# A change to a kernel

A Trainium2 kernel in raw Bass. Each change is traced through the code before it is run; then its result is given, and at the end why.

## The inputs

From the reference program:

~~~python
kernel_name = 'mk_perceiver_d2_seqx_r2_3d34b5'
~~~

The reference program's inputs, by name, type and shape:

~~~text
x: float32 [8, 64, 512]
ctx_1024: float32 [8, 1601, 512]
L0_xattn_q_w: float32 [512, 512]
L0_xattn_q_b: float32 [512]
L0_xattn_k_w: float32 [512, 512]
L0_xattn_k_b: float32 [512]
L0_xattn_v_w: float32 [512, 512]
L0_xattn_v_b: float32 [512]
L0_xattn_o_w: float32 [512, 512]
L0_xattn_o_b: float32 [512]
L0_attn_Wq: float32 [512, 1024]
L0_attn_Wk: float32 [512, 1024]
L0_attn_Wv: float32 [512, 1024]
L0_attn_Wo: float32 [1024, 512]
L0_attn_bo: float32 [512]
L0_ffn_w_gate: float32 [1408, 512]
L0_ffn_w_up: float32 [1408, 512]
L0_ffn_w_down: float32 [512, 1408]
L1_xattn_Wq: float32 [512, 512]
L1_xattn_bq: float32 [512]
L1_xattn_Wk: float32 [512, 512]
L1_xattn_bk: float32 [512]
L1_xattn_Wv: float32 [512, 512]
L1_xattn_bv: float32 [512]
L1_xattn_Wo: float32 [512, 512]
L1_xattn_bo: float32 [512]
L1_xattn_rel_k_table: float32 [65, 32]
L1_xattn_rel_v_table: float32 [65, 32]
L1_attn_ln1_g: float32 [512]
L1_attn_ln1_b: float32 [512]
L1_attn_ln2_g: float32 [512]
L1_attn_ln2_b: float32 [512]
L1_attn_time_decay: float32 [512]
L1_attn_time_first: float32 [512]
L1_attn_time_mix_k: float32 [512]
L1_attn_time_mix_v: float32 [512]
L1_attn_time_mix_r: float32 [512]
L1_attn_att_Wk: float32 [512, 512]
L1_attn_att_Wv: float32 [512, 512]
L1_attn_att_Wr: float32 [512, 512]
L1_attn_att_Wo: float32 [512, 512]
L1_attn_cm_k: float32 [512]
L1_attn_cm_r: float32 [512]
L1_attn_ffn_Wk: float32 [2048, 512]
L1_attn_ffn_Wr: float32 [512, 512]
L1_attn_ffn_Wv: float32 [512, 2048]
L1_ffn_Win: float32 [512, 64]
L1_ffn_bin_: float32 [64]
L1_ffn_W1: float32 [64, 16]
L1_ffn_b1: float32 [64, 16]
L1_ffn_W2: float32 [64, 16]
L1_ffn_b2: float32 [64]
L1_ffn_Wout: float32 [64, 512]
L1_ffn_bout: float32 [512]
~~~

## The kernel

This version passes the check below. Parts that the changes do not touch are left out, as marked.

~~~python
from contextlib import ExitStack
import numpy as np
import concourse.bass as bass
from concourse import mybir
from concourse.alu_op_type import AluOpType as ALU
ACT = mybir.ActivationFunctionType
AX = mybir.AxisListType
F32 = mybir.dt.float32
F32R = mybir.dt.float32r
U32 = mybir.dt.uint32
P = 128
B, SQ, D = 8, 64, 512
SK = 1601
TOK = B * SQ
NT = TOK // P
KC = D // P
NH = 16
# ... lines 18 to 40 left out
    def tensor(self, name, shape, dt=F32):
        t = self.nc.alloc_sbuf_tensor_at(name, shape, dt, offset=self.at)
        self.placed[name] = (self.at, shape)
        self.at += -(-4 * int(np.prod(shape[1:])) // 32) * 32
        return t
# ... lines 46 to 79 left out
    def tensor(self, pe, t, bank, src, ident):
        pe.wait_ge(self.tile_ready, t + 1)
        for c in range(KC):
            last = self.nc.tensor.transpose(bank[:, c * P:(c + 1) * P], src[:, t, c * P:(c + 1) * P], ident)
        last.then_inc(self.transposed, 1)
# ... lines 85 to 87 left out
def linear_to_tokens(nc, bank, xt, t, w, n0, n1, chunks=KC):
    for c in range(chunks):
        last = nc.tensor.matmul(bank[:, 0:n1 - n0], xt[:, c, t * P:(t + 1) * P], w[:, c, n0:n1],
                                start=(c == 0), stop=(c == chunks - 1))
    return last
def linear_to_features(nc, bank, w, g, xt, chunks=KC):
    for c in range(chunks):
        last = nc.tensor.matmul(bank, w[:, c, g * P:(g + 1) * P], xt[:, c, :], start=(c == 0), stop=(c == chunks - 1))
    return last
class Queries:
    def __init__(self, nc, s, turned, ready):
        self.nc, self.s, self.turned, self.ready = nc, s, turned, ready
    def scalar(self, act, t):
        act.wait_ge(self.turned, t + 1)
        for h in range(4):
            rows = slice(32 * h, 32 * h + 32)
            for b in range(2):
                self.nc.scalar.copy(self.s.BQ[rows, h // 2:HP:2, 2 * t + b, (h % 2) * SQ:(h % 2 + 1) * SQ],
                                    self.s.bank(4 + t)[rows, :].rearrange("p (g b q) -> p g b q", g=KC, b=2)[:, :, b, :]).then_inc(self.ready, 1)
    def tensor(self, pe, t):
        pe.wait_ge(self.ready, 8 * (t + 1))
def local_projections(nc, sem, s):
    with ExitStack() as ctx:
# ... lines 111 to 125 left out
        S = {n: sem("b1_" + n) for n in "x_hi x_lo k_hi k_lo v_hi v_lo q_hi q_lo xt_hi xt_lo".split()}
# ... lines 127 to 132 left out
        bank = s.bank
# ... lines 134 to 142 left out
        queries = Queries(nc, s, qt_ps, sem("bq0_in"))
        block = ctx.enter_context(nc.Block())
        @block.sync
        def _(sp):
            sp.dma_start(kvx[:], s.dram["ctx64"]).then_inc(l_ctx, 16)
            sp.dma_start(w0k[:], s.dram["w0k"]).then_inc(l_wk, 16)
            sp.dma_start(s.X[:], s.dram["x"]).then_inc(l_x, 16)
# ... lines 150 to 153 left out
            sp.dma_start(s.mask[:], s.dram["mask"]).then_inc(l_const, 16)
# ... lines 155 to 159 left out
        def _(pe):
# ... lines 161 to 174 left out
            def project(dst, x_hi, x_lo, n, t):
                return split_product(nc, dst, ((lambda c: x_hi[:, c, tile(t)], lambda c: x_lo[:, c, tile(t)]),
                                               (lambda c: hi[n][:, c, :], lambda c: lo[n][:, c, :])))
            pe.wait_ge(S["v_lo"], KC)
            for t in range(NT):
                project(bank(4 + t), hi["x"], lo["x"], "v", t).then_inc(kv_ps, 1)
# ... lines 181 to 185 left out
            for t in range(NT):
                pe.wait_ge(S["xt_lo"], t + 1)
                pe.wait_ge(kv_out, NT + t + 1)
                project(bank(4 + t), xt_hi, s.xt_lo, "q", t).then_inc(q_ps, 1)
# ... lines 190 to 192 left out
                for g in range(KC):
                    last = nc.tensor.transpose(bank(t)[:, g * P:(g + 1) * P], rk[:, t, g * P:(g + 1) * P], s.ident[:])
                last.then_inc(kt_ps, 1)
            for t in range(NT):
                pe.wait_ge(q_roped, t + 1)
                for g in range(KC):
                    last = nc.tensor.transpose(bank(4 + t)[:, g * P:(g + 1) * P], rq[:, t, g * P:(g + 1) * P], s.ident[:])
                last.then_inc(qt_ps, 1)
        @block.scalar
        def _(act):
            for n, loaded in (("x", l_ctx), ("k", l_wk), ("v", l_wv), ("q", l_wq)):
                act.wait_ge(loaded, 16)
                for c in range(KC):
                    nc.scalar.copy(hi[n][:, c], whole[n][:, c]).then_inc(S[n + "_hi"], 1)
            for t in range(NT):
                act.wait_ge(nm.transposed, t + 1)
                nc.scalar.copy(xt_hi[:, :, t * P:(t + 1) * P], bank(t).rearrange("p (c n) -> p c n", c=KC)).then_inc(S["xt_hi"], 1)
            for t in range(NT):
                act.wait_ge(kt_ps, t + 1)
                nc.scalar.copy(s.KT[:, 0:KC, t * P:(t + 1) * P],
                               bank(t).rearrange("p (g n) -> p g n", g=KC)).then_inc(kq_in, 1)
            act.wait_ge(bq_zero, 1)
            queries.scalar(act, 0)
        @block.gpsimd
        def _(pool):
            ch = Chain(pool, pl)
            ch.link(nc.gpsimd.memset(s.half[:], -0.5))
            nc.gpsimd.memset(s.BQ[:], 0.0).then_inc(bq_zero, 1)
            for t in range(NT):
                nm.pool(pool, t)
            pool.wait_ge(l_const, 16 * 7)
            for t in range(NT):
                pool.wait_ge(kv_out, t + 1)
                rotate(nc.gpsimd, ch, yk, rk, tk, t).then_inc(k_roped, 1)
                pool.wait_ge(k_roped, t + 1)
        @block.vector
        def _(dve):
            ch = Chain(dve, dv)
            def rest(n):
                for c in range(KC):
                    dve.wait_ge(S[n + "_hi"], c + 1)
                    nc.vector.tensor_tensor(lo[n][:, c], whole[n][:, c], hi[n][:, c].bitcast(F32), ALU.subtract).then_inc(S[n + "_lo"], 1)
            rest("x"), rest("k")
            dve.wait_ge(l_x, 16)
            nm.vector(dve, ch, s.X, s.XN)
            rest("v")
            dve.wait_ge(l_kb, 16)
            for t in range(NT):
                dve.wait_ge(kv_ps, t + 1)
                nc.vector.tensor_tensor(yk[:, t, :], bank(t), s.bias["kb"][:], ALU.add).then_inc(kv_out, 1)
            rest("q")
            dve.wait_ge(l_const, 16 * 7)
            for t in range(NT):
                dve.wait_ge(kv_ps, NT + t + 1)
                nc.vector.tensor_tensor(s.V[:, t, 0:D], bank(4 + t), s.bias["vb"][:], ALU.add).then_inc(kv_out, 1)
            for t in range(NT):
                dve.wait_ge(S["xt_hi"], t + 1)
                nc.vector.tensor_tensor(s.xt_lo[:, :, t * P:(t + 1) * P], bank(t).rearrange("p (c n) -> p c n", c=KC),
                                        xt_hi[:, :, t * P:(t + 1) * P].bitcast(F32), ALU.subtract).then_inc(S["xt_lo"], 1)
            for t in range(NT):
                dve.wait_ge(q_ps, t + 1)
                nc.vector.tensor_tensor(yq[:, t, :], bank(4 + t), s.bias["qb"][:], ALU.add).then_inc(q_out, 1)
                dve.wait_ge(q_out, t + 1)
                rotate(nc.vector, ch, yq, rq, tq, t).then_inc(q_roped, 1)
                dve.wait_ge(q_roped, t + 1)
    return queries
def small_attention(nc, sem, s, name, dh, scale, mask, w_out, out_bias, prefetch, at, nm, pt_at=None, beside=None, queries=None):
    with ExitStack() as ctx:
        m = Region(nc, at)
        sb = lambda n, shape: m.tensor(name + n, shape)
        per = P // dh
        groups = NH // per
        pairs_in_group = per // 2
        sc = s.XN[:].rearrange("p a n -> p (a n)").rearrange("p (t b h k) -> p t b h k", t=2, b=2, h=HP)
        pr = s.XT[:].rearrange("p a n -> p (a n)").rearrange("p (t h b k) -> p t h b k", t=2, h=HP, b=2)
        pT = (Region(nc, pt_at) if pt_at else m).tensor(name + "pT", [P, 2, HP, P])
        oT = sb("oT", [P, groups, TOK])
        mx, sm = sb("mx", [P, 2, 2, HP]), sb("sm", [P, 2, 2, HP])
        assert m.at <= nc.sbuf_usable_end
        s_ps, s_free, shifted, exped, p_ready = (sem(name + n) for n in ("s_ps", "s_free", "shifted", "exped", "p_ready"))
# ... lines 273 to 278 stand in the diff
            for n, dst, src in prefetch:
                sp.dma_start(dst, src).then_inc(s.loaded[n], 16)
        @block.tensor
        def _(pe):
# ... lines 283 to 293 stand in the diff
            def values(t):
                pe.wait_ge(p_ready, t + 1)
                if t >= 1:
                    pe.wait_ge(pt_out, t)
                for hp in range(HP):
                    last = nc.tensor.transpose(bank(2 + hp // 4)[:, hp % 4 * P:(hp % 4 + 1) * P],
                                               pr[:, t % 2, hp, :, :].rearrange("p b k -> p (b k)"), s.ident[:])
                last.then_inc(pt_ps, 1)
            def context(t):
                pe.wait_ge(pt_out, t + 1)
                if t >= 1:
                    pe.wait_ge(o_out, t)
                for b in range(2):
                    for h in range(NH):
                        g, r = h // per, h % per * dh
                        last = nc.tensor.matmul(bank(4 + b)[r:r + dh, g * SQ:(g + 1) * SQ],
                                                s.V[b * SQ:(b + 1) * SQ, t, h * dh:(h + 1) * dh],
                                                pT[b * SQ:(b + 1) * SQ, t % 2, h // 2, h % 2 * SQ:(h % 2 + 1) * SQ],
                                                start=True, stop=True)
# ... lines 313 to 349 stand in the diff
                    dve.wait_ge(s_free, t + 1)
                    both = sc[:, t % 2]
                ch.link(nc.vector.tensor_reduce(mx[:, t % 2], both, AX.X, ALU.max))
                last = nc.vector.tensor_tensor(sc[:, t % 2], both, mx[:, t % 2].unsqueeze(3).broadcast_to([P, 2, HP, SQ]),
                                               ALU.subtract)
                last.then_inc(shifted, 1)
            def weigh(t):
                dve.wait_ge(exped, t + 1)
                ch.link(nc.vector.tensor_reduce(sm[:, t % 2], sc[:, t % 2], AX.X, ALU.add))
                ch.link(nc.vector.reciprocal(sm[:, t % 2], sm[:, t % 2]))
                if t >= 2:
                    dve.wait_ge(pt_ps, t - 1)
                nc.vector.tensor_tensor(pr[:, t % 2].rearrange("p h b k -> p b h k"), sc[:, t % 2],
                                        sm[:, t % 2].unsqueeze(3).broadcast_to([P, 2, HP, SQ]),
                                        ALU.mult).then_inc(p_ready, 1)
# ... lines 365 to 383 stand in the diff
            residual(NT - 1)
            nm.apply(dve, NT - 1, s.X, s.XN)
        @block.scalar
        def _(act):
            def exponentials(t):
                act.wait_ge(shifted, t + 1)
                nc.scalar.activation(sc[:, t % 2], sc[:, t % 2], ACT.Exp, scale=scale).then_inc(exped, 1)
            if queries:
                for t in range(1, NT):
                    queries.scalar(act, t)
            exponentials(0)
            for t in range(NT):
                if t + 1 < NT:
                    exponentials(t + 1)
                act.wait_ge(pt_ps, t + 1)
                if t >= 2:
                    act.wait_ge(o_ps, t - 1)
                nc.scalar.copy(pT[:, t % 2].rearrange("p h n -> p (h n)"),
                               s.PS[:, 2:4, :].rearrange("p b n -> p (b n)")).then_inc(pt_out, 1)
                act.wait_ge(o_ps, t + 1)
                nc.scalar.copy(oT[:, :, t * P:(t + 1) * P].rearrange("p g (b q) -> p b g q", b=2),
                               s.PS[:, 4:6, 0:groups * SQ].rearrange("p b (g q) -> p b g q", q=SQ)).then_inc(o_out, 1)
                if beside:
                    beside.scalar(act, 2)
        @block.gpsimd
        def _(pool):
            for t in range(NT):
                nc.gpsimd.tensor_tensor(s.X[:, t, :], s.X[:, t, :], s.bias[out_bias][:], ALU.add).then_inc(xb_ready, 1)
            for t in range(NT):
                nm.pool(pool, t)
def split_product(nc, bank, parts, chunks=KC):
    (w_hi, w_lo), (x_hi, x_lo) = parts
    k = 0
    for w, x in ((w_hi, x_hi), (w_lo, x_hi), (w_hi, x_lo)):
        for c in range(chunks):
            last = nc.tensor.matmul(bank, w(c), x(c), start=(k == 0), stop=(k == 3 * chunks - 1))
            k += 1
    return last
GATE_GROUPS = ((0, 4), (4, 8), (8, IC))
GATE_ROWS = 4
WU_AHEAD = 5
class GateRounding:
    GRIDS = 4
    def __init__(self, nc, sem, s):
        self.nc, self.s, self.wg = nc, s, s.w["wg"]
        self.grids = Region(nc, s.xn_at).tensor("gate_grid", [P, self.GRIDS, D])
        self.loaded = [sem(f"gate_loaded{g}") for g in range(len(GATE_GROUPS))]
        self.divided, self.sized, self.added, self.rounded = (
            sem("gate_" + n) for n in ("divided", "sized", "added", "rounded"))
    def scale_of(self, r):
        return self.s.gate_scale[:, r].unsqueeze(2).broadcast_to([P, D // BLOCK, BLOCK])
    def load(self, sp):
        for g, (a, b) in enumerate(GATE_GROUPS):
            sp.dma_start(self.wg[:, a:b], self.s.dram["wg"][:, a:b]).then_inc(self.loaded[g], 16)
    def scales_of(self, dve, ch, g):
        v, (a, b) = self.nc.vector, GATE_GROUPS[g]
        dve.wait_ge(self.loaded[g], 16)
        for r in range(a, b):
            ch.add(v.tensor_reduce(self.s.gate_scale[:, r], blocks(self.wg[:, r]), AX.X, ALU.max, apply_absolute_value=True))
        ch.sync()
        sc, inv = self.s.gate_scale[:, a:b], self.s.gate_inverse[:, 0:b - a]
        ch.link(v.tensor_scalar(sc, sc, float(np.float32(1 / 6)), 1e-12, ALU.mult, ALU.max))
        ch.link(v.reciprocal(inv, sc))
        ch.link(v.tensor_scalar(inv, inv, -(1.0 - 2.0 ** -23), None, ALU.mult))
    def divide(self, dve, *rows):
        for r in rows:
            a = next(a for a, b in GATE_GROUPS if a <= r < b)
            inv = self.s.gate_inverse[:, r - a].unsqueeze(2).broadcast_to([P, D // BLOCK, BLOCK])
            self.nc.vector.tensor_tensor(blocks(self.wg[:, r]), blocks(self.wg[:, r]), inv, ALU.mult).then_inc(self.divided, 1)
    def size(self, act, r):
        act.wait_ge(self.divided, r + 1)
        if r >= self.GRIDS:
            act.wait_ge(self.rounded, r - self.GRIDS + 1)
        self.nc.scalar.activation(self.grids[:, r % self.GRIDS], self.wg[:, r], ACT.Abs, scale=WeightRounding.GRID).then_inc(self.sized, 1)
    def add(self, dve, *rows):
        for r in rows:
            q, grid = self.wg[:, r], self.grids[:, r % self.GRIDS]
            dve.wait_ge(self.sized, r + 1)
            self.nc.vector.scalar_tensor_tensor(q, grid, WeightRounding.GRID, q, ALU.max, ALU.add).then_inc(self.added, 1)
    def subtract(self, dve, *rows):
        for r in rows:
            q, grid = self.wg[:, r], self.grids[:, r % self.GRIDS]
            dve.wait_ge(self.added, r + 1)
            self.nc.vector.scalar_tensor_tensor(q, grid, WeightRounding.GRID, q, ALU.max, ALU.subtract).then_inc(self.rounded, 1)
    def join(self, dve, *rows):
        for r in rows:
            dve.wait_ge(self.rounded, r + 1)
            self.nc.vector.tensor_tensor(blocks(self.wg[:, r]), blocks(self.wg[:, r]), self.scale_of(r), ALU.mult)
def self_projections(nc, sem, s, nm):
    with ExitStack() as ctx:
        bq_zero = sem("bq1_zero")
        names = "k_ps k_out q_ps q_out v_ps v_out xt_hi xt_lo k_hi k_lo q_hi q_lo v_hi v_lo dve_step"
        S = {n: sem("b3_" + n) for n in names.split()}
        bank = s.bank
        m = Region(nc, s.tail)
        wk_hi, wq_hi = m.tensor("w1k_hi", [P, KC, 2 * D], F32R), m.tensor("w1q_hi", [P, KC, 2 * D], F32R)
        wv_hi = wk_hi
        xt_hi = Region(nc, s.bias_at).tensor("xt1_hi", [P, KC, TOK], F32R)
        xt_lo = s.xt_lo
        whole = {n: s.w["w1" + n] for n in "kqv"}
        hi = {"k": wk_hi, "q": wq_hi, "v": wv_hi}
        lo = {n: s.kept.rounded("w1" + n) for n in "kqv"}
# ... lines 486 to 500 left out
        def _(pool):
            nc.gpsimd.memset(s.BQ[:], 0.0).then_inc(bq_zero, 1)
# ... lines 503 to 523 left out
        def _(act):
# ... lines 525 to 542 left out
            for g in range(HP):
                rounded("v", g)
                act.wait_ge(S["q_ps"], g + 1)
                for h in range(2):
                    rows = slice(64 * h, 64 * h + 64)
                    nc.scalar.copy(s.BQ[rows, g, :, h * SQ:(h + 1) * SQ],
# ... lines 549 to 596 left out
class Fp4:
# ... lines 598 to 607 left out
    def divide(self, dve, ch, n, x):
# ... lines 609 to 611 left out
        ch.link(v.tensor_reduce(sc, x, AX.X, ALU.max, apply_absolute_value=True))
# ... lines 613 to 634 left out
class WeightRounding:
# ... lines 636 to 652 left out
    def vector(self, dve, ch, count):
        v = self.nc.vector
        for n in range(self.started, min(self.started + count, self.CHUNKS), 2):
# ... lines 656 to 660 left out
            for k in range(2):
                ch.add(v.tensor_reduce(self.scale_of(n + k), self.chunk(n + k), AX.X, ALU.max, apply_absolute_value=True))
# ... lines 663 to 697 left out
def fp4_layer(nc, sem, s, nm, after):
# ... lines 699 to 711 left out
    values = Region(nc, s.after_base)
    s.wv_hi, s.wv_lo = values.tensor("wv_hi", [P, KC, D], F32R), values.tensor("wv_lo", [P, KC, D], F32R)
    s.wv_end = values.at
# ... lines 715 to 727 left out
    g_ps, u_ps, silu_done, h_done, y_ps, x_done = (sem("b5_" + n) for n in ("g_ps", "u_ps", "silu", "h_done", "y_ps", "x_done"))
    bank = s.bank
# ... lines 730 to 742 left out
    groups = [([w[:, r, c * P:(c + 1) * P] for c in range(KC)], wT[:, :, r * P:(r + 1) * P])
              for w, wT in ((wg, wgT), (wu, wuT)) for r in range(IC)]
    WEIGHTS = len(groups)
    ends = []
    for name, j, _ in chunks:
        if name == "x":
            groups.append(([s.XN[:, j, c * P:(c + 1) * P] for c in range(KC)], s.XT[:, :, j * P:(j + 1) * P]))
        else:
            w, wT = (wd, wdT) if name == "d" else (h, hT)
            groups += [([w[:, j, c * P:(c + 1) * P] for c in range(c0, min(c0 + 4, IC))],
                        wT[:, c0:min(c0 + 4, IC), j * P:(j + 1) * P]) for c0 in range(0, IC, 4)]
        ends.append(len(groups))
# ... lines 755 to 763 left out
    with nc.Block() as block:
# ... lines 765 to 776 left out
        def _(dve):
            ch = Chain(dve, dv)
            def divide(n):
# ... lines 780 to 782 left out
                elif name == "d":
# ... lines 784 to 800 left out
            def residual(t):
                dve.wait_ge(y_ps, t + 1)
                nc.vector.tensor_tensor(s.X[:, t, :], s.X[:, t, :], bank(6 + t % 2), ALU.add).then_inc(x_done, 1)
                dve.wait_ge(x_done, t + 1)
                after.moments(ch, t, s.X)
            whole(X0)
            for k in by_vector:
                to = groups[k][1]
# ... lines 809 to 813 left out
            divide(H0 + 2), product(10), complete(H0 + 2), product(11), divide(H0 + 3), residual(0), complete(H0 + 3), residual(1)
            after.apply(dve, 0, s.X, s.XN)
# ... lines 816 to 818 left out
            residual(2)
            after.apply(dve, 1, s.X, s.XN)
            dve.wait_ge(s.l_wkv, 32)
            dve.wait_ge(turned, len(groups))
            nc.vector.tensor_copy(s.wv_hi[:], s.raw_wv[:]).then_inc(v_hi, 1)
            after.apply(dve, 2, s.X, s.XN)
            dve.wait_ge(v_hi, 1)
            nc.vector.tensor_tensor(s.wv_lo[:], s.raw_wv[:], s.wv_hi[:].bitcast(F32), ALU.subtract).then_inc(v_lo, 1)
            residual(3)
            after.apply(dve, 3, s.X, s.XN)
# ... lines 829 to 833 left out
        def _(act):
            def empty(ks):
                for k in ks:
                    to = groups[k][1]
# ... lines 838 to 858 left out
        def _(pe):
# ... lines 860 to 864 left out
            def turn(ks):
                for k in ks:
                    if k >= 2:
                        wait_copied(pe, k - 2)
                    for c, src in enumerate(groups[k][0]):
# ... lines 870 to 872 left out
            for kind, k in ORDER:
# ... lines 874 to 876 left out
                elif kind == "gu":
# ... lines 878 to 883 left out
                    linear_to_tokens(nc, bank(2 + k % 2), s.XT, t, wgT, a, b).then_inc(g_ps, 1)
                    linear_to_tokens(nc, bank(4 + k % 2), s.XT, t, wuT, a, b).then_inc(u_ps, 1)
                elif kind == "down":
                    pe.wait_ge(turned_out, copied_by_scalar(ends[H0 + k]))
                    if k >= 2:
                        pe.wait_ge(x_done, k - 1)
                    linear_to_tokens(nc, bank(6 + k % 2), hT, k, wdT, 0, D, IC).then_inc(y_ps, 1)
            pe.wait_ge(turned_out, copied_by_scalar(len(groups)))
# ... lines 892 to 980 left out
def cross_attention(nc, sem, s, nm, after, after2):
    rel_scr = nc.dram_tensor("rel_scr", [B, PAIRS, P, SKEW], F32, kind="Internal").ap()
    p_scr = nc.dram_tensor("p_scr", [PAIRS, P, SKEW], F32, kind="Internal").ap()
    bank = s.bank
# ... lines 985 to 1018 left out
    names = ("l_small zeroed p_zeroed one_set q_ps q_out k_hi k_lo dve_step bias_ready relk_ready "
             "split_hi split_lo k_ps v_ps k_out_act k_out_dve v_out rel_ps rel_out_act rel_out_dve "
             "s_ps corrected s_out peaked exped t_ps et_out pv_done r_ps r_out inverted normed e_stored near_loaded "
             "biased y_ps added").split()
    S = {n: sem("x_" + n) for n in names}
# ... lines 1024 to 1029 left out
    def wait_copied(eng, unit):
        if unit[0] == "v":
            eng.wait_ge(S["v_out"], V_NTH[unit])
        elif on_dve(unit):
# ... lines 1034 to 1042 left out
    def wait_k_free(eng, b, c):
        if c == NCH - 1:
            eng.wait_ge(S["s_ps"], len(S_JOBS) * b + 4)
        elif b >= 1:
# ... lines 1047 to 1077 left out
    with nc.Block() as block:
# ... lines 1079 to 1118 left out
        def _(pool):
# ... lines 1120 to 1133 left out
            for t in range(NT):
                nc.gpsimd.tensor_tensor(s.X[:, t, :], s.X[:, t, :], s.b3o[:], ALU.add).then_inc(S["biased"], 1)
# ... lines 1136 to 1139 left out
        def _(pe):
# ... lines 1141 to 1184 left out
            def scores(b, job):
                c, o = S_JOBS[job]
                n = keys_of_chunk(c)[1]
                if o == 0:
                    for g in range(KC):
                        wait_copied(pe, ("k", (b * NCH + c), b, c, g))
                if b == 0 and job == 0:
                    pe.wait_ge(S["rel_out_act"], 2 * B)
                    pe.wait_ge(S["rel_out_dve"], 2 * B)
                else:
                    pe.wait_ge(S["s_out"], 4 * (b * len(S_JOBS) + job))
                for gg in range(2):
                    for r in range(4):
                        rows = slice(32 * r, 32 * r + 32)
                        last = nc.tensor.matmul(bank(r)[64 * gg:64 * gg + 64, 0:n], qT[rows, 2 * o + gg, b * SQ:(b + 1) * SQ],
                                                K[c][rows, 2 * o + gg, 0:n], start=True, stop=True)
                last.then_inc(S["s_ps"], 1)
# ... lines 1202 to 1222 left out
            def weigh(b, kt):
                pe.wait_ge(S["et_out"], T_GROUPS * b + 2 * kt + 2)
                if kt == 0:
                    pe.wait_ge(S["normed"], b)
                end = kt == KT_TILES
                if not end:
                    pe.wait_ge(S["v_out"], b * KT_TILES + kt + 1)
                n = EDGE if end else keys_of_tile(kt)[1]
                for o in range(OCT):
                    for gg in range(2):
                        for r in range(4):
                            g = 2 * o + gg
                            h = 4 * g + r
                            value = relv[:, 0:DH] if end else V[0:n, (b * KT_TILES + kt) % V_RING, h * DH:(h + 1) * DH]
                            last = nc.tensor.matmul(bank(BANK_O)[32 * r:32 * r + 32, g * SQ:(g + 1) * SQ], value,
                                                    ET[0:n, (2 * kt + o) % ET_RING, r * P + gg * SQ:r * P + (gg + 1) * SQ],
                                                    start=(kt == 0 and g == 0), stop=end, skip_group_check=True)
                last.then_inc(S["pv_done"], 1)
# ... lines 1241 to 1251 left out
            def output(t):
# ... lines 1253 to 1257 left out
                linear_to_tokens(nc, bank(2 + t % 2), s.YT, t, s.w3o, 0, D).then_inc(S["y_ps"], 1)
            for p, ba, items in PERIODS:
                for kind, k in items:
# ... lines 1261 to 1264 left out
                    elif kind == "s":
                        scores(p, k)
                    elif kind == "t":
                        turn(ba, k)
                    elif kind == "p":
                        weigh(ba, k)
                    elif kind == "r":
                        spread_inverse(ba, k)
                    elif kind == "o":
                        output(k)
        @block.scalar
        def _(act):
# ... lines 1277 to 1320 left out
            for p, ba, items in PERIODS:
                for kind, k in items:
# ... lines 1323 to 1328 left out
                    elif kind == "t":
                        turned(ba, k)
                    elif kind == "s" and k == len(S_JOBS) - 1:
                        exponentials(p)
                    elif kind == "r":
                        inverse_copy(ba, k)
        @block.vector
        def _(dve):
# ... lines 1337 to 1375 left out
            def score_copies(b, job):
# ... lines 1377 to 1381 left out
                if c == 0:
                    dve.wait_ge(corr_loaded, 16 * PAIRS * (b + 1))
                    dve.wait_ge(S["e_stored"], 32 * b)
                    first = s.PS[:, 0:4, 0:EDGE]
# ... lines 1386 to 1397 left out
                if job == len(S_JOBS) - 1:
                    dve.wait_ge(S["s_out"], 4 * (b + 1) * len(S_JOBS))
                    ch.link(v.tensor_reduce(peak[:], tops[:], AX.X, ALU.max))
# ... lines 1401 to 1411 left out
            def add_output(t):
                dve.wait_ge(S["biased"], t + 1)
                dve.wait_ge(S["y_ps"], t + 1)
                v.tensor_tensor(s.X[:, t, :], s.X[:, t, :], bank(2 + t % 2), ALU.add).then_inc(S["added"], 1)
            def norms(t):
                dve.wait_ge(S["added"], t + 1)
                after.moments(ch, t, s.X)
                dve.wait_ge(S["v_ps"], len(V_NTH))
                after.apply(dve, t, s.X, s.x0)
# ... lines 1421 to 1423 left out
            for p, ba, items in PERIODS:
                for kind, k in items:
                    if kind == "u" and k % 2:
# ... lines 1427 to 1429 left out
                        elif on_dve(unit):
# ... lines 1431 to 1433 left out
                    elif kind == "s":
                        score_copies(p, k)
                    elif kind == "t" and k == 6:
                        invert(ba)
                    elif kind == "o":
                        add_output(k)
                    elif kind == "l":
                        norms(k)
                    elif kind == "norm":
# ... lines 1443 to 1455 left out
def cross_output(nc, sem, s, nm, nm2):
    last = NT - 1
    dv = sem("b8_dve_step")
    y_ps, x_done = (sem("b8_" + n) for n in ("y_ps", "x_done"))
    out = s.bank(4)
    with nc.Block() as block:
# ... lines 1462 to 1465 left out
        def _(pe):
            linear_to_tokens(nc, out, s.YT, last, s.w3o, 0, D).then_inc(y_ps, 1)
# ... lines 1468 to 1472 left out
        def _(dve):
            ch = Chain(dve, dv)
            dve.wait_ge(y_ps, 1)
            nc.vector.tensor_tensor(s.X[:, last, :], s.X[:, last, :], out, ALU.add).then_inc(x_done, 1)
            dve.wait_ge(x_done, 1)
            nm.moments(ch, last, s.X)
            nm.apply(dve, last, s.X, s.x0)
# ... lines 1480 to 1490 left out
    def tensor(self, pe, nm):
        s = self.s
        pe.wait_ge(nm.tile_ready, NT)
        for c in range(KC):
            for t in range(NT):
                last = self.nc.tensor.transpose(s.bank(c)[:, t * P:(t + 1) * P], s.XN[:, t, c * P:(c + 1) * P], s.ident[:])
            last.then_inc(self.turned, 1)
# ... lines 1498 to 1514 left out
def time_mix(nc, sem, s, nm, after):
# ... lines 1516 to 1532 left out
    names = ("mixed k_ps v_ps r_ps k_in v_in gate_in pads dve_step decay_exp biases top_done rectified "
             "exps num_pool den_part num_part den_ps num_ps inverted gated y_ps x_done").split()
    S = {n: sem("b9_" + n) for n in names}
    bank = s.bank
    row = lambda ap: ap.rearrange("p b q -> p (b q)")
    with nc.Block() as block:
        @block.tensor
        def _(pe):
# ... lines 1541 to 1580 left out
            for c in range(KC):
                pe.wait_ge(S["gated"], c + 1)
                for t in range(NT):
                    last = nc.tensor.matmul(bank(t), gate[:, c].rearrange("p b q -> p (b q)")[:, t * P:(t + 1) * P], w["awo"][:, c, :],
                                            start=(c == 0), stop=(c == KC - 1))
                    if c == KC - 1:
                        last.then_inc(S["y_ps"], 1)
# ... lines 1588 to 1625 left out
        def _(dve):
# ... lines 1627 to 1662 left out
            for t in range(NT):
                dve.wait_ge(S["y_ps"], t + 1)
                v.tensor_tensor(s.x0[:, t, :], s.x0[:, t, :], bank(t), ALU.add).then_inc(S["x_done"], 1)
                dve.wait_ge(S["x_done"], t + 1)
# ... lines 1667 to 1670 left out
def channel_mix(nc, sem, s, nm, after):
# ... lines 1672 to 1696 left out
    S = {n: sem("b10_" + n) for n in ("l_v mixed k_hi k_lo x_hi x_lo h_ps relu squared h_hi h_lo one v_split r_ps gate_in kv_ps "
                                      "x_sum x_done dve_step u_ps unit inner acc biased o_ps out_done stored").split()}
    bank = s.bank
    flat = lambda x: x.rearrange("p c b q -> p c (b q)")
    AHEAD = 4
    with nc.Block() as block:
        @block.sync
        def _(sp):
# ... lines 1705 to 1708 left out
            for t in range(NT):
                sp.wait_ge(S["out_done"], t + 1)
                sp.dma_start(s.out[:, t, :], s.X[:, t, :]).then_inc(S["stored"], 16)
            sp.wait_ge(S["stored"], 16 * NT)
        @block.gpsimd
        def _(pool):
# ... lines 1715 to 1722 left out
            for t in range(NT):
                nc.gpsimd.tensor_tensor(s.X[:, t, :], s.X[:, t, :], s.x0[:, t, :], ALU.add).then_inc(S["x_sum"], 1)
            pool.wait_ge(s.loaded["kan"], 64)
            for t in range(NT):
                after.pool(pool, t)
                pool.wait_ge(after.tile_ready, t + 1)
                nc.gpsimd.tensor_tensor(s.X[:, t, :], s.X[:, t, :], bout[:], ALU.add).then_inc(S["biased"], 1)
# ... lines 1730 to 1828 left out
        def _(dve):
# ... lines 1830 to 1852 left out
            def residual(t):
                out = flat(y[:])[:, t]
                dve.wait_ge(S["kv_ps"], t + 1)
                dve.wait_ge(S["gate_in"], t + 1)
                dve.wait_ge(S["x_sum"], t + 1)
                ch.link(v.tensor_tensor(out, bank(4 + t), gate[:, t, :], ALU.mult))
                v.tensor_tensor(s.X[:, t, :], s.X[:, t, :], out, ALU.add).then_inc(S["x_done"], 1)
                dve.wait_ge(S["x_done"], t + 1)
                after.moments(ch, t, s.X)
                after.apply(dve, t, s.X, s.XN)
# ... lines 1863 to 1872 left out
            def add_output(t):
                dve.wait_ge(S["biased"], t + 1)
                dve.wait_ge(S["o_ps"], t + 1)
                v.tensor_tensor(s.X[:, t, :], s.X[:, t, :], bank(t), ALU.add).then_inc(S["out_done"], 1)
            residual(0), inner_sum(0), residual(1), add_output(0), inner_sum(1), residual(2), add_output(1), residual(3)
# ... lines 1878 to 1880 left out
def perceiver_kernel(nc, dram, out):
    s = Shared()
    s.dram, s.out = dram, out
    with ExitStack() as kept:
        sem = lambda name: kept.enter_context(nc.semaphore(name))
        s.PS = kept.enter_context(nc.psum_tensor("PS", [P, 8, D], F32))
        s.bank = lambda i: s.PS[:, i, :]
        m = Region(nc, nc.sbuf_base)
        s.X = m.tensor("X", [P, NT, D])
# ... lines 1890 to 1906 left out
        s.mask = m.tensor("mask", [P, SQ])
        s.KT, s.V = m.tensor("KT", [P, HP, TOK]), m.tensor("V", [P, NT, 2 * D])
        s.BQ = m.tensor("BQ", [P, HP, B, P])
# ... lines 1910 to 1920 left out
        with nc.cleanup_on_exit():
            queries = local_projections(nc, step, s)
            small_attention(nc, step, s, "a0_", 32, 32 ** -0.5, True, "w0o", "ob", [(n, s.w[n][:], dram[n]) for n in ("w1k", "w1q", "w1v")],
                            s.tail, n1, queries=queries)
# ... lines 1925 to 1937 left out
def layouts(i):
# ... lines 1939 to 1943 left out
    a = {
# ... lines 1945 to 1948 left out
        "mask": np.where(np.arange(SQ)[None, :] <= q[:, None], 0.0, -1e30).astype(np.float32),
# ... lines 1950 to 1999 left out
~~~

## The check

Each version is built for the chip and then run in the instruction-level simulator with its race detector on. The run must end, and the outputs must be finite and agree with the reference within bounds. A version can fail by a data race, a semaphore race, a deadlock, NaN or inf, wrong values, a read of memory that it has not written, or a refusal by the build. The simulator fills memory that was never written with NaN and refuses most reads of bytes that still belong to an earlier tile.

## Change 1, to the kernel above

~~~diff
--- before.py
+++ after.py
@@ -273,6 +273,8 @@
         pt_ps, pt_out, o_ps, o_out, y_ps, x_done = (sem(name + n) for n in ("pt_ps", "pt_out", "o_ps", "o_out", "y_ps", "x_done"))
         xb_ready, dv = sem(name + "xb_ready"), sem(name + "dve_step")
         bank = s.bank
+        score_bank = lambda t: 6 * (t % 2)
+        y_bank = lambda t: score_bank(t // 2) + t % 2
         block = ctx.enter_context(nc.Block())
         @block.sync
         def _(sp):
@@ -283,11 +285,11 @@
             def scores(t):
                 if queries:
                     queries.tensor(pe, t)
-                if t >= 1:
-                    pe.wait_ge(s_free if mask else shifted, t)
+                if t >= 2:
+                    pe.wait_ge(s_free if mask else shifted, t - 1)
                 for b in range(2):
                     for hp in range(HP):
-                        last = nc.tensor.matmul(bank(b)[:, hp * SQ:(hp + 1) * SQ], s.BQ[:, hp, 2 * t + b, :],
+                        last = nc.tensor.matmul(bank(score_bank(t) + b)[:, hp * SQ:(hp + 1) * SQ], s.BQ[:, hp, 2 * t + b, :],
                                                 s.KT[:, hp // pairs_in_group, (2 * t + b) * SQ:(2 * t + b + 1) * SQ],
                                                 start=True, stop=True)
                 last.then_inc(s_ps, 1)
@@ -313,37 +315,25 @@
                 last.then_inc(o_ps, 1)
             def project(t):
                 pe.wait_ge(o_out, t + 1)
-                if t >= 2:
-                    pe.wait_ge(x_done, t - 1)
-                linear_to_tokens(nc, bank(6 + t % 2), oT, t, s.w[w_out], 0, D, groups).then_inc(y_ps, 1)
+                pe.wait_ge(s_free if mask else shifted, 3 + t // 2)
+                linear_to_tokens(nc, bank(y_bank(t)), oT, t, s.w[w_out], 0, D, groups).then_inc(y_ps, 1)
             pe.wait_ge(s.loaded[w_out], 16)
-            if mask:
-                scores(0), scores(1), values(0), scores(2), context(0), values(1), scores(3), context(1)
-                values(2), project(0), context(2), values(3), project(1), context(3), project(2), project(3)
-            else:
-                scores(0)
-                for t in range(NT):
-                    if t + 1 < NT:
-                        scores(t + 1)
-                    if t >= 1:
-                        project(t - 1)
-                    values(t)
-                    context(t)
-                project(NT - 1)
+            scores(0), scores(1), values(0), scores(2), context(0), values(1), scores(3), context(1), project(0)
+            values(2), context(2), project(1), values(3), project(2), context(3), project(3)
         @block.vector
         def _(dve):
             ch = Chain(dve, dv)
             def residual(t):
                 dve.wait_ge(xb_ready, NT)
                 dve.wait_ge(y_ps, t + 1)
-                nc.vector.tensor_tensor(s.X[:, t, :], bank(6 + t % 2), s.X[:, t, :], ALU.add).then_inc(x_done, 1)
+                nc.vector.tensor_tensor(s.X[:, t, :], bank(y_bank(t)), s.X[:, t, :], ALU.add).then_inc(x_done, 1)
                 dve.wait_ge(x_done, t + 1)
                 nm.moments(ch, t, s.X)
             def soften(t):
                 if t >= 2:
                     dve.wait_ge(exped, t - 1)
                 dve.wait_ge(s_ps, t + 1)
-                both = s.PS[:, 0:2, :].rearrange("p b (h k) -> p b h k", k=SQ)
+                both = s.PS[:, score_bank(t):score_bank(t) + 2, :].rearrange("p b (h k) -> p b h k", k=SQ)
                 if mask:
                     m = s.mask[:].unsqueeze(1).unsqueeze(1).broadcast_to([P, 2, HP, SQ])
                     nc.vector.tensor_tensor(sc[:, t % 2], both, m, ALU.add).then_inc(s_free, 1)
@@ -365,19 +355,11 @@
             def other(count):
                 if beside:
                     beside.vector(dve, ch, count)
-            soften(0)
-            for t in range(NT):
-                weigh(t)
-                if t + 1 < NT:
-                    soften(t + 1)
-                other(2)
-                if t >= 1 and not mask:
-                    residual(t - 1)
+            soften(0), soften(1), weigh(0), other(2), soften(2), weigh(1), other(2), soften(3), weigh(2), other(2)
+            residual(0), weigh(3), other(2), residual(1)
             if beside:
                 beside.finish(dve, ch)
-            if mask:
-                for t in range(NT - 1):
-                    residual(t)
+            residual(2)
             dve.wait_ge(p_ready, NT)
             for t in range(NT - 1):
                 nm.apply(dve, t, s.X, s.XN)
~~~

### Trace

1. The diff in order.
 - New `score_bank = 6 * (t % 2)` and `y_bank = score_bank(t // 2) + t % 2`: these choose PSUM banks.
 - `scores`: the wait moves from `t >= 1`, value t, to `t >= 2`, value t - 1. The matmuls go to `bank(score_bank(t) + b)`.
 - `project`: the `x_done` wait goes, a wait for `3 + t // 2` on `s_free`/`shifted` comes in, and the output is `bank(y_bank(t))`.
 - PE order: one list replaces the masked and unmasked ones.
 - `residual` reads `bank(y_bank(t))`; `soften` reads `score_bank(t)` and the bank after it.
 - DVE order: soften(0), soften(1), weigh(0), soften(2), weigh(1), soften(3), weigh(2), residual(0), weigh(3), residual(1), residual(2), with `other(2)` after each weigh.

2. Bank numbers. Scores for t = 0, 1, 2, 3 go to banks 0-1, 6-7, 0-1, 6-7. Projections go to banks 0, 1, 6, 7. `values` uses banks 2-3 and `context` uses 4-5, so within this block's own products only scores and projections share banks.

3. Are scores overwritten before they are read? scores(2) writes 0-1 after `s_free` (or `shifted`) >= 1, so soften(0) has read them. scores(3) writes 6-7 after >= 2, so soften(1) has read them. With the mask, the add carrying `s_free` is the only PSUM read. Without it, the subtract carrying `shifted` is the second and last PSUM read. This closes.

4. Do projections land on unread scores? project(0) and project(1) wait for 3, so soften(2) has left banks 0-1. project(2) and project(3) wait for 4, so soften(3) has left 6-7. Each projection has a bank of its own, so the dropped `x_done` wait guarded a reuse that no longer exists. This closes.

5. Is `sc` reused too early? soften(2) writes `sc[:, 0]`, which weigh(0) reads just before on DVE. The guard is `dve.wait_ge(s_ps, 3)`: the PE list puts values(0), which waits `p_ready >= 1`, before scores(2), and matmuls complete in program order. So `s_ps` = 3 implies that weigh(0) finished. For soften(3), `s_ps` = 4 follows values(1), hence weigh(1). The Exp in place is covered by `exped >= t - 1`. `pr` keeps its `pt_ps` wait. No hole here.

6. Can the new lists deadlock? First trips: scores(0) and scores(1) need no DVE work; values(0) needs weigh(0), which needs Exp 0, which needs soften(0). scores(2) needs soften(0). context(0) needs `pt_out` 1. Middle: project(0) needs `o_out` 1 and soften(2), and soften(2) needs scores(2), issued earlier. values(2) needs weigh(2), which precedes residual(0) on DVE. residual(0) needs project(0), issued before values(2). Last: project(2) needs `o_out` 3, from context(2), and soften(3). residual(1) follows weigh(3) and needs project(1), which precedes values(3). No cycle appears. The bodies of `beside` are partly left out. Its k-th ACT call comes after the k-th `oT` copy, whose inputs need only softens and weighs placed before the k-th `other(2)`.

7. Who else used banks 6 and 7 at the start of the block? Previously scores stayed in 0-1 and 6-7 were first written by project(0), very late. Now scores(1) writes 6-7 second on PE. In the first block `queries` is passed, and ACT begins with
`for t in range(1, NT): queries.scalar(act, t)`, which copies from `self.s.bank(4 + t)[rows, :]`.
 For t = 1, 2, 3 those are banks 5, 6, 7. They hold rotated, transposed queries written by the previous block: `nc.tensor.transpose(bank(4 + t)...)` in `local_projections`. Only t = 0 is copied there, by `queries.scalar(act, 0)`. So banks 6 and 7 are live when this block starts.

8. Does some wait hold scores(1) until ACT has emptied banks 6 and 7? Each `queries.scalar` makes 4 x 2 = 8 copies with +1 on `ready`: after t = 0 it is 8, after t = 1 it is 16, after t = 2 it is 24, after t = 3 it is 32. `queries.tensor(pe, 1)` is `pe.wait_ge(self.ready, 8 * (t + 1))`, that is 16. That value says bank 5 is copied; bank 6 needs 24 and bank 7 needs 32. The `s_free` wait no longer applies at t = 1, and even value 1 there would mean soften(0), which depends on scores(0) alone and not on ACT's later copies. `pe.wait_ge(s.loaded[w_out], 16)` is a weight load and says nothing about ACT. The only other wait between it and scores(1) in the printed code is scores(0)'s wait for 8 on `ready`, which covers the t = 0 copies alone.

9. Running it: ACT reaches `ready` = 16 and starts the eight copies of bank 6 (four row quadrants, two batches). PE is released by the same 16 and issues scores(1): for b = 0, eight matmuls write all 128 partitions and 512 columns of bank 6, then for b = 1 the same on bank 7. These overlap ACT's reads of the same quadrants. The PSUM page of the Trainium skill states that a TensorE write with a ScalarE read on one bank and quadrant is a collision the hardware does not arbitrate. The bytes are the same too: tile 2 and tile 3 queries are destroyed or read mid-change.

10. Could the later BQ waits repair it? scores(2) waits for 24 and scores(3) for 32, but those follow scores(1) on PE. They order the BQ reads only, not the overwritten source banks. Before the change, `pT` copies and `exponentials(0)` sat behind all the query copies on ACT, so values, context and projection were safe; scores(1) has no such ancestor.

11. Weighing: ring reuse, projection banks, `sc` slots and queue order all close. The unguarded access is scores(1) into banks 6-7 against ACT's copies for t = 2 and 3. It has no ordering on any schedule. Overwritten queries would also give wrong values, but the race is met first, in the first attention block. The forecast is a data race.

Verdict before the run: it fails with a data race (chance of passing: 3 in 100).

### Result

The version failed with a data race.

~~~text
PsumBankConflict: PSUM bank conflict (core 0): PE WRITE(PS) and the earlier Activation READ(PS) both use PSUM bank 6, partitions 0-31, and nothing orders them: the earlier instruction is Activation instruction #42 and engine PE is only synchronized with Activation instructions through #40.
Prior Instruction I-963 : ACT TensorCopy out=[dt.float32@BQ_70_set+640:[[8192, 32], [2048, 4], [1, 64]]] in=[dt.float32@PS_set+3136:[[4096, 32], [128, 4], [1, 64]]]  update:S[bq0_in]++1
Current Instruction I-609 :  PE Matmult wait:S[bq0_in]>=16 out=[dt.float32@PS_set+3072:[[4096, 128], [1, 64]]] in=[dt.float32@KT_68_set+128:[[4096, 128], [1, 64]], dt.float32@BQ_70_set+256:[[8192, 128], [1, 128]]] start_tensor_calc=True stop_tensor_calc=True tile_size=(128, 128) tile_position=(0, 0) 
~~~

## Trying a fix

Step 8 of the trace found this: PE's wait is `S[bq0_in]>=16`, covering Activation through #40. Activation #42, the tile-2 copy at `PS_set+3136`, is unordered against bank 6 (`PS_set+3072`). From `scores(1)` on, `scores` must wait for all 32 copies.

~~~diff
--- before.py
+++ after.py
@@ -285,5 +285,5 @@
             def scores(t):
                 if queries:
-                    queries.tensor(pe, t)
+                    queries.tensor(pe, NT - 1 if t else 0)
                 if t >= 2:
                     pe.wait_ge(s_free if mask else shifted, t - 1)
~~~

With t = 1 the wait becomes 8 * NT = 32, so every read of banks 6 and 7 precedes `scores(1)`; `scores(0)` keeps its 8. ACT issues those copies before `exponentials(0)`, and they need only the previous block's transposes, so no cycle arises. The new bank and queue orders were hidden so far, and the partly left-out `beside` code could still expose a fault, but the counts close. Chance of passing: 88 in 100.

The patched version passed the check.

The pass confirms that waiting for 32 cures the bank conflict and that the new lists run to the end; the patched version was not run on a chip. It gives up the overlap of `scores(1)` with ACT's copies for t = 2 and 3. The forecast's "every read of banks 6 and 7 precedes `scores(1)`" is false: `soften(1)`, `soften(3)`, `residual(2)` and `residual(3)` read them later.

## Why change 1 failed

The deciding rule is in the Trainium skill's PSUM page: two engines on one bank and quadrant must be ordered. In the original kernel this block first wrote bank 6 in `project(0)`, whose `o_out` wait counts an ACT copy issued after all the query copies. A run on a chip could be harmed: where the two accesses overlap in time, the chip raises `PSUM_COLLISION` and the read mostly returns wrong data.

The trace in hindsight. Steps 7 and 8 decided it: they ask which engine still reads the banks, and what the count in the wait proves about those reads. One clause of step 7 is false: before the change `project(0)` wrote only bank 6, and `project(1)` was the first in this block to write bank 7.

The first run does not settle steps 3 to 6, since it stopped at the bank conflict. The patched version keeps the change's lists, banks and other waits, raises only the query wait, and passes in the simulator, which supports those steps and the claim of no deadlock. In step 6 the `beside` part rested partly on left-out bodies. The wrong values named in step 11 were not shown by a run; in the patched version the query copies are ordered before the write.

To carry over. When a change moves a write to other PSUM banks, list what the previous block left there and which engine still reads it, then check that some wait before the first write orders it after those last reads. A wait for the operands of the write need not do so.
